# A change to a kernel

A Trainium2 kernel in Tile. Each change is traced through the code before it is run; then its result is given, and at the end why.

## The inputs

From the reference program:

~~~python
kernel_name = 'mk_decoder_preln_d1_seqx_r4_0e5453'
~~~

The reference program's inputs, by name, type and shape:

~~~text
x: float32 [8, 512, 256]
ctx_1024: float32 [8, 512, 256]
L0_attn_W_A: float32 [16, 256]
L0_attn_W_V: float32 [256, 256]
L0_attn_W_O: float32 [256, 256]
L0_attn_b_O: float32 [256]
L0_xattn_WK: float32 [256, 256]
L0_xattn_WV: float32 [256, 256]
L0_xattn_WQ: float32 [256, 256]
L0_ffn_router_w: float32 [256, 16]
L0_ffn_wg_r: float32 [16, 256, 64]
L0_ffn_wu_r: float32 [16, 256, 64]
L0_ffn_wd_r: float32 [16, 64, 256]
L0_ffn_wg_s: float32 [2, 256, 128]
L0_ffn_wu_s: float32 [2, 256, 128]
L0_ffn_wd_s: float32 [2, 128, 256]
~~~

## The kernel

This version passes the check below.

~~~python
from contextlib import ExitStack, nullcontext
import concourse.bass as bass
import concourse.tile as tile
from concourse import mybir
from concourse._compat import with_exitstack
from concourse.masks import make_causal_mask, make_identity
F32 = mybir.dt.float32
I32 = mybir.dt.int32
AF = mybir.ActivationFunctionType
ALU = mybir.AluOpType
AX = mybir.AxisListType
PSUM = bass.MemoryType.PSUM
DRAM = bass.MemoryType.DRAM
P = 128
B, S, D = 8, 512, 256
NT = S // P
KC = D // P
H, HD = 16, 16
NE = 16
MR = 64
NRT = NE * MR // P
NMT = NRT + 2
NSH = 2
GROUPS = ((0, 1, 2, 3, 4, 5), (6, 7))
XW = D + 2
FAR = float(1 << 16)
QT = 4
def n_tiles(g):
    n = (len(GROUPS[g]) * S * 2 + NE * (P - 1)) // P
    return -(-n // QT) * QT
EPS = 1e-5
ZW = P + S
HPT = 4
MASKED = -1e30
def merged(*lists):
    at = [((i + 0.5) / len(x), n, i) for n, x in enumerate(lists) for i in range(len(x))]
    return [lists[n][i] for _, n, i in sorted(at)]
def idle(n):
    return [lambda: None] * n
@with_exitstack
def decoder_layer(ctx: ExitStack, tc: tile.TileContext, x, ctxT, waT, wvT, woT, bo, wkT, xwv, wqT, wr, wg, wu, wd, out):
    nc = tc.nc
    const = ctx.enter_context(tc.tile_pool(name="const", bufs=1))
    sb = ctx.enter_context(tc.tile_pool(name="sb", bufs=2))
    small = ctx.enter_context(tc.tile_pool(name="small", bufs=4))
    dram = ctx.enter_context(tc.tile_pool(name="dram", bufs=2, space=DRAM))
    ps = ctx.enter_context(tc.tile_pool(name="ps", bufs=2, space=PSUM))
    st = [dict() for _ in range(B)]
    def load_x(b):
        st[b]["x"] = sb.tile([P, NT, D], F32, tag="x", bufs=4, name=f"x{b}")
        nc.sync.dma_start(out=st[b]["x"], in_=x[b].rearrange("(c p) d -> p c d", p=P))
    def load_ctx(b):
        st[b]["ctxT"] = sb.tile([P, KC, S], F32, tag="ctxT", bufs=1, name=f"ctxT{b}")
        nc.sync.dma_start(out=st[b]["ctxT"], in_=ctxT[b])
    load_x(0)
    ident = const.tile([P, P], F32, name="ident")
    make_identity(nc, ident)
    mask = const.tile([P, P], F32, name="mask")
    make_causal_mask(nc, mask, MASKED)
    power = const.tile([P, NT], F32, name="power")
    nc.gpsimd.memset(power, -0.5)
    rank_i = const.tile([P, NT, NE], I32, name="rank_i")
    nc.gpsimd.iota(rank_i, pattern=[[0, NT], [-1, NE]], base=NE, channel_multiplier=0)
    rank = const.tile([P, NT, NE], F32, name="rank")
    nc.vector.tensor_copy(rank, rank_i)
    ones = const.tile([P, P], F32, name="ones")
    nc.gpsimd.memset(ones, 1.0)
    before = const.tile([P, P], F32, name="before")
    nc.gpsimd.affine_select(out=before, in_=ones, compare_op=ALU.is_gt, fill=0.0, base=0, pattern=[[1, P]], channel_multiplier=-1)
    def counted(name, shape, pattern, channel):
        i = const.tile(shape, I32, name=f"{name}_i")
        nc.gpsimd.iota(i, pattern=pattern, base=0, channel_multiplier=channel)
        f = const.tile(shape, F32, name=name)
        nc.vector.tensor_copy(f, i)
        return f
    nmax = max(len(g) for g in GROUPS) * NT
    tok = counted("tok", [P, nmax], [[P, nmax]], 1)
    own = tok[:, 0:1]
    expert_no = counted("expert_no", [P, NE], [[1, NE]], 0)
    def load(name, src, shape, tag=None):
        t = sb.tile(shape, F32, tag=tag, name=name) if tag else const.tile(shape, F32, name=name)
        nc.sync.dma_start(out=t, in_=src)
        return t
    wa_sb = load("wa_sb", waT, [P, KC, H])
    wv_sb = load("wv_sb", wvT, [P, KC, D])
    wq_sb = load("wq_sb", wqT, [P, KC, D], "qT")
    wk_sb = load("wk_sb", wkT, [P, KC, D], "v2")
    load_ctx(0)
    xwv_sb = load("xwv_sb", xwv, [P, KC, D])
    load_x(1)
    wo_sb = load("wo_sb", woT, [P, KC, D])
    bo_sb = load("bo_sb", bo.partition_broadcast(P), [P, 1, D])
    wr_sb = load("wr_sb", wr, [P, KC, NE])
    wg_sb = load("wg_sb", wg[:, :, NRT * P:], [P, KC, NSH * P])
    wu_sb = load("wu_sb", wu[:, :, NRT * P:], [P, KC, NSH * P])
    wd_sb = load("wd_sb", wd[:, NRT:, :], [P, NSH, D])
    wgu_r = const.tile([P, 2, KC, NE * MR], F32, name="wgu_r")
    wdn_d = dram.tile([NE, MR, D], F32, tag="wdn_d", bufs=1, name="wdn_d")
    def load_experts():
        last = st[0]["T_ins"]
        for n, w in enumerate((wg, wu)):
            with tc.issue_after(last):
                last = nc.sync.dma_start(out=wgu_r[:, n], in_=w[:, :, :NE * MR]).ins
        for o in range(2):
            with tc.issue_after(last):
                last = nc.sync.dma_start(out=wdn_d.rearrange("(t o) m d -> o t m d", o=2)[o], in_=wd[o * MR:(o + 1) * MR, :NRT, :].rearrange("m t d -> t m d")).ins
    blank = dram.tile([P, XW], F32, tag="blank", bufs=1, name="blank")
    def load_blank():
        t = sb.tile([P, XW], F32, tag="pr", bufs=2, name="blank_sb")
        nc.gpsimd.memset(t, 0.0)
        nc.gpsimd.memset(t[:, 0:1], FAR)
        nc.sync.dma_start(out=blank, in_=t)
    grp = []
    for g, bs in enumerate(GROUPS):
        n = len(bs) * S
        first = const.tile([P, NE], F32, name=f"first{g}")
        nc.vector.tensor_scalar_mul(first, expert_no, float(n + P))
        xg = dram.tile([NE * (n + P) + P, XW], F32, tag=f"xg{g}", bufs=1, name=f"xg{g}")
        grp.append({
            "g": g, "n": n, "first": first, "xg": xg,
            "yg": dram.tile([2 * n, D], F32, tag=f"yg{g}", bufs=1, name=f"yg{g}"),
        })
    nc.vector.tensor_scalar_mul(wa_sb, wa_sb, HD ** -0.5)
    qk_sb = const.tile([P, KC, D], F32, name="qk_sb")
    def make_qk():
        for m in range(KC):
            pq = ps.tile([P, 512], F32, tag="mm", bufs=3, name=f"pqk{m}")
            for k in range(KC):
                nc.tensor.matmul(pq[:, :D], wq_sb[:, k, m * P:(m + 1) * P], wk_sb[:, k, :], start=(k == 0), stop=(k == KC - 1))
            nc.scalar.mul(qk_sb[:, m, :], pq[:, :D], D ** -0.5)
    v_bufs = [const.tile([P, NT // 2, H, 2 * HD], F32, name=f"vh{i}") for i in range(2)]
    half_i = const.tile([P, 3], I32, name="half_i")
    nc.gpsimd.iota(half_i, pattern=[[0, 3]], base=0, channel_multiplier=1)
    for i in range(2):
        nc.vector.tensor_single_scalar(half_i[:, i:i + 1], half_i[:, 2:3], 4 + i, ALU.logical_shift_right)
    half = const.tile([P, 3], F32, name="half")
    nc.vector.tensor_copy(half, half_i)
    odd, even = half[:, 0:1], half[:, 1:2]
    nc.vector.scalar_tensor_tensor(odd, half[:, 1:2], -2.0, half[:, 0:1], ALU.mult, ALU.add)
    nc.vector.tensor_scalar(even, odd, -1.0, 1.0, ALU.mult, ALU.add)
    def measured(src, c, stats):
        nc.vector.bn_stats(stats["bn"][:, c, :], src[:, c, :])
        nc.vector.bn_aggr(stats["mv"][:, c, :], stats["bn"][:, c, :])
    def new_stats(b, n):
        return {
            "bn": small.tile([P, NT, 6], F32, tag="bn", name=f"bn{n}_{b}"),
            "mv": small.tile([P, NT, 2], F32, tag="mv", name=f"mv{n}_{b}"),
            "rs": small.tile([P, NT], F32, tag="rs", name=f"rs{n}_{b}"),
        }
    def normed(b, src, stats, n, cs, into=None):
        lo, hi = cs[0], cs[-1] + 1
        ve = small.tile([P, NT], F32, tag="ve", name=f"ve{n}_{b}_{lo}")
        nc.vector.tensor_scalar_add(ve[:, lo:hi], stats["mv"][:, lo:hi, 1], EPS)
        nc.gpsimd.tensor_tensor(stats["rs"][:, lo:hi], ve[:, lo:hi], power[:, lo:hi], ALU.pow)
        got = []
        for c in cs:
            xn = into[:, c, -D:] if into is not None else sb.tile([P, D], F32, tag="xn", bufs=2, name=f"xn{n}_{b}_{c}")
            nc.vector.tensor_scalar(
                xn, src[:, c, :], stats["mv"][:, c, 0:1], stats["rs"][:, c:c + 1], ALU.subtract, ALU.mult
            )
            got.append(xn)
        return got
    def transposed(b, xns, dst, n, cs):
        w = len(cs) * P
        for k in range(KC):
            pt = ps.tile([P, 512], F32, tag="tr", bufs=2, name=f"pt{n}_{b}_{cs[0]}_{k}")
            for i, xn in enumerate(xns):
                nc.tensor.transpose(pt[:, i * P:(i + 1) * P], xn[:, k * P:(k + 1) * P], ident)
            to = dst[:, k, cs[0] * P:cs[0] * P + w]
            if k == 0:
                nc.scalar.copy(to, pt[:, :w])
            else:
                nc.vector.tensor_copy(to, pt[:, :w])
    def ln1(b, cs):
        def f():
            s = st[b]
            if cs[0] == 0:
                s["st1"] = new_stats(b, 1)
                s["xn1"] = sb.tile([P, NT, D], F32, tag="xn1", bufs=1, name=f"xn1_{b}")
            for c in cs:
                measured(s["x"], c, s["st1"])
            normed(b, s["x"], s["st1"], 1, cs, s["xn1"])
        return f
    def steps_front(b):
        s = st[b]
        steps = []
        def tr1(cs):
            def f():
                if cs[0] == 0:
                    s["xnT"] = sb.tile([P, KC, S], F32, tag="xT", bufs=4, name=f"xnT{b}")
                transposed(b, [s["xn1"][:, c, :] for c in cs], s["xnT"], 1, cs)
            return f
        steps += [tr1([0, 1]), tr1([2, 3])]
        def zsoft():
            pz = ps.tile([P, 512], F32, tag="mm", bufs=3, name=f"pz{b}")
            for k in range(KC):
                nc.tensor.matmul(pz[:H, :], wa_sb[:, k, :], s["xnT"][:, k, :], start=(k == 0), stop=(k == KC - 1))
            nm = small.tile([H, 1], F32, tag="znm", name=f"znm{b}")
            nc.vector.tensor_reduce(nm, pz[:H, :], AX.X, ALU.max, negate=True)
            zp = sb.tile([H, ZW], F32, tag="pr", bufs=2, name=f"zp{b}")
            nc.gpsimd.memset(zp[:, :P], 0.0)
            zs = small.tile([H, 1], F32, tag="zs", name=f"zs{b}")
            nc.scalar.activation(zp[:, P:], pz[:H, :], AF.Exp, bias=nm, accum_out=zs)
            zr = small.tile([H, 1], F32, tag="zr", name=f"zr{b}")
            nc.vector.reciprocal(zr, zs)
            nc.vector.tensor_scalar_mul(zp[:, P:], zp[:, P:], zr)
            zd = dram.tile([H, ZW], F32, tag="zd", name=f"zd{b}")
            nc.sync.dma_start(out=zd, in_=zp)
            s["T"] = []
            for q in range(H // HPT):
                t = sb.tile([P, HPT, S], F32, tag="T", bufs=4, name=f"T{b}_{q}")
                src = bass.AP(zd.tensor, zd.offset + q * HPT * ZW + 1, [[1, P], [ZW, HPT], [1, S]])
                s["T_ins"] = nc.sync.dma_start(out=t, in_=src).ins
                s["T"].append(t)
        steps.append(zsoft)
        def values(jp):
            def f():
                vh = v_bufs[b % 2]
                pv = ps.tile([P, 2, D], F32, tag="mm", bufs=3, name=f"pv{b}_{jp}")
                xr = sb.tile([P, KC, 2, P], F32, tag="h", bufs=3, name=f"xr{b}_{jp}")
                pair = s["xnT"][:, :, 2 * jp * P:2 * (jp + 1) * P]
                nc.scalar.copy(xr, pair.rearrange("p k (i t) -> p k i t", t=P)[:, :, :, ::-1])
                for i in range(2):
                    for k in range(KC):
                        nc.tensor.matmul(pv[:, i, :], xr[:, k, i, :], wv_sb[:, k, :], start=(k == 0), stop=(k == KC - 1))
                for o in range(2):
                    dst = vh[:, jp, o::2, :].rearrange("p h (i d) -> p h i d", d=HD)
                    src = pv.rearrange("p i (h o d) -> p h o i d", o=2, d=HD)[:, :, o]
                    if o == 0:
                        nc.scalar.copy(dst, src)
                    else:
                        nc.vector.tensor_copy(dst, src[:, :, ::-1, :])
            return f
        steps += [values(0), values(1)]
        def queries(m):
            def f():
                if m == 0:
                    s["qT"] = sb.tile([P, KC, S], F32, tag="qT", name=f"qT{b}")
                pq = ps.tile([P, 512], F32, tag="mm", bufs=3, name=f"pq{b}_{m}")
                for k in range(KC):
                    nc.tensor.matmul(pq, qk_sb[:, k, m * P:(m + 1) * P], s["ctxT"][:, k, :], start=(k == 0), stop=(k == KC - 1))
                nc.scalar.copy(s["qT"][:, m, :], pq)
            return f
        def context_values(jp):
            def f():
                if jp == 0:
                    s["v2"] = sb.tile([P, NT, D], F32, tag="v2", name=f"v2_{b}")
                pv = ps.tile([P, 2, D], F32, tag="mm", bufs=3, name=f"pv2_{b}_{jp}")
                for i in range(2):
                    j = 2 * jp + i
                    for k in range(KC):
                        nc.tensor.matmul(pv[:, i, :], s["ctxT"][:, k, j * P:(j + 1) * P], xwv_sb[:, k, :], start=(k == 0), stop=(k == KC - 1))
                nc.scalar.copy(s["v2"][:, 2 * jp:2 * jp + 2, :], pv)
                if jp == 1 and b + 1 < B:
                    load_ctx(b + 1)
            return f
        def bias():
            nc.gpsimd.tensor_tensor(s["x"], s["x"], bo_sb.to_broadcast([P, NT, D]), ALU.add)
        if b == 0:
            steps.append(make_qk)
        steps += [queries(0), queries(1), context_values(0), context_values(1), bias]
        return steps
    def loaded(G, last, engine, ap, most):
        with tc.issue_after(G[last]) if last in G else nullcontext():
            return nc.values_load_multi_w_load_instructions(
                ap, [engine], min_val=0, max_val=most, skip_runtime_bounds_check_because="one-hot sums of constants and counts of rows, bounded by them")[1]
    def steps_back(b):
        s = st[b]
        steps = []
        def conv(hh, jp):
            def f():
                if hh == 0 and jp == 0:
                    s["oT"] = sb.tile([P, KC, S], F32, tag="oT", bufs=1, name=f"oT{b}")
                if jp == 0:
                    s["pc"] = [ps.tile([P, 512], F32, tag="mm", bufs=3, name=f"pc{b}_{hh}_{o}") for o in range(2)]
                for o in range(2):
                    for g in range(4):
                        h = 8 * hh + 2 * g + o
                        nc.tensor.matmul(
                            s["pc"][o][32 * g:32 * g + 32, 2 * jp * P:],
                            v_bufs[b % 2][:, jp, h, :],
                            s["T"][h // HPT][:, h % HPT, :S - 2 * jp * P],
                            start=(jp == 0),
                            stop=(jp == NT // 2 - 1),
                        )
            return f
        def summed(hh):
            def f():
                (pe, po), to = s["pc"], s["oT"][:, hh, :]
                late, moved = (sb.tile([P, S - P], F32, tag="h", bufs=3, name=f"late{b}_{hh}_{i}") for i in range(2))
                nc.scalar.mul(to, pe, even)
                nc.scalar.mul(late, po[:, :S - P], even)
                nc.vector.scalar_tensor_tensor(late, pe[:, :S - P], odd, late, ALU.mult, ALU.add)
                nc.vector.scalar_tensor_tensor(to, po, odd, to, ALU.mult, ALU.add)
                nc.vector.stream_shuffle(moved, late, [*range(HD, 2 * HD), *range(HD)])
                nc.vector.tensor_tensor(to[:, P:], to[:, P:], moved, ALU.add)
            return f
        for hh in range(2):
            steps += [conv(hh, 0), conv(hh, 1), summed(hh)]
        def proj(cp):
            def f():
                if cp == 0:
                    s["st2"] = new_stats(b, 2)
                    s["kT"] = sb.tile([P, KC, S], F32, tag="xT", bufs=4, name=f"kT{b}")
                po = ps.tile([P, 2, D], F32, tag="mm", bufs=3, name=f"po{b}_{cp}")
                for i in range(2):
                    c = 2 * cp + i
                    for k in range(KC):
                        nc.tensor.matmul(po[:, i, :], s["oT"][:, k, c * P:(c + 1) * P], wo_sb[:, k, :], start=(k == 0), stop=(k == KC - 1))
                xs = s["x"][:, 2 * cp:2 * cp + 2, :]
                nc.vector.tensor_tensor(xs, po, xs, ALU.add)
                for c in (2 * cp, 2 * cp + 1):
                    measured(s["x"], c, s["st2"])
                s["xn2", cp] = normed(b, s["x"], s["st2"], 2, [2 * cp, 2 * cp + 1])
            return f
        def tr2(cp):
            def f():
                transposed(b, s["xn2", cp], s["kT"], 2, [2 * cp, 2 * cp + 1])
            return f
        def scores(i):
            def f():
                w = (i + 1) * P
                pc = ps.tile([P, 512], F32, tag="mm", bufs=3, name=f"psc{b}_{i}")
                for k in range(KC):
                    nc.tensor.matmul(pc[:, :w], s["qT"][:, k, i * P:w], s["kT"][:, k, :w], start=(k == 0), stop=(k == KC - 1))
                nc.vector.tensor_tensor(pc[:, w - P:w], pc[:, w - P:w], mask, ALU.add)
                nm = small.tile([P, 1], F32, tag="nm", name=f"nm{b}_{i}")
                nc.vector.tensor_reduce(nm, pc[:, :w], AX.X, ALU.max, negate=True)
                pr = sb.tile([P, ZW], F32, tag="pr", bufs=2, name=f"pr{b}_{i}")
                sm = small.tile([P, 1], F32, tag="sm", name=f"sm{b}_{i}")
                nc.scalar.activation(pr[:, :w], pc[:, :w], AF.Exp, bias=nm, accum_out=sm)
                ri = small.tile([P, 1], F32, tag="ri", name=f"ri{b}_{i}")
                nc.vector.reciprocal(ri, sm)
                s["pr", i], s["ri", i] = pr, ri
            return f
        def probsT(i):
            def f():
                w = (i + 1) * P
                pt = ps.tile([P, 512], F32, tag="tr", bufs=2, name=f"ppt{b}_{i}")
                for j in range(i + 1):
                    nc.tensor.transpose(pt[:, j * P:(j + 1) * P], s["pr", i][:, j * P:(j + 1) * P], ident)
                s["pT", i] = sb.tile([P, S], F32, tag="pT", name=f"pT{b}_{i}")
                if i % 2 == 0:
                    nc.vector.tensor_copy(s["pT", i][:, :w], pt[:, :w])
                else:
                    nc.scalar.copy(s["pT", i][:, :w], pt[:, :w])
            return f
        def attend(i):
            def f():
                pa = ps.tile([P, 512], F32, tag="mm", bufs=3, name=f"pa{b}_{i}")
                for j in range(i + 1):
                    nc.tensor.matmul(pa[:, :D], s["pT", i][:, j * P:(j + 1) * P], s["v2"][:, j, :], start=(j == 0), stop=(j == i))
                xs = s["x"][:, i, :]
                nc.vector.scalar_tensor_tensor(xs, pa[:, :D], s["ri", i], xs, ALU.mult, ALU.add)
                if i == 0:
                    s["st3"] = new_stats(b, 3)
                    s["row"] = [sb.tile([P, NT, XW], F32, tag="row", bufs=2, name=f"row{b}_{r}") for r in range(2)]
                    s["x2T"] = sb.tile([P, KC, S], F32, tag="xT", bufs=4, name=f"x2T{b}")
                measured(s["x"], i, s["st3"])
                if i % 2 == 1:
                    s["xn3", i // 2] = normed(b, s["x"], s["st3"], 3, [i - 1, i], s["row"][0])
                    nc.gpsimd.tensor_copy(s["row"][1][:, i - 1:i + 1, 2:], s["row"][0][:, i - 1:i + 1, 2:])
            return f
        def tr3(cp):
            def f():
                transposed(b, s["xn3", cp], s["x2T"], 3, [2 * cp, 2 * cp + 1])
            return f
        steps += [proj(0), proj(1), tr2(0), scores(0), scores(1), tr2(1), probsT(0), scores(2), probsT(1), attend(0), scores(3),
                  attend(1), probsT(2), attend(2), probsT(3), tr3(0), attend(3), tr3(1)]
        def router():
            pl = ps.tile([P, 512], F32, tag="mm", bufs=3, name=f"pl{b}")
            pl3 = pl[:, :NT * NE].rearrange("p (c e) -> p c e", e=NE)
            for c in range(NT):
                for k in range(KC):
                    nc.tensor.matmul(pl3[:, c, :], s["x2T"][:, k, c * P:(c + 1) * P], wr_sb[:, k, :], start=(k == 0), stop=(k == KC - 1))
            n = [0]
            def new(shape):
                n[0] += 1
                return small.tile(shape, F32, tag=f"r{n[0]}", bufs=1, name=f"r{n[0]}_{b}")
            def wide(t):
                return t.unsqueeze(2).to_broadcast([P, NT, NE])
            tt, red = nc.vector.tensor_tensor, nc.vector.tensor_reduce
            lm, sh, e, su, rc, pb = new([P, NT]), new([P, NT, NE]), new([P, NT, NE]), new([P, NT]), new([P, NT]), new([P, NT, NE])
            red(lm, pl3, AX.X, ALU.max)
            tt(sh, pl3, wide(lm), ALU.subtract)
            nc.scalar.activation(e, sh, AF.Exp)
            red(su, e, AX.X, ALU.add)
            nc.vector.reciprocal(rc, su)
            tt(pb, e, wide(rc), ALU.mult)
            one, top = [], []
            left = pb
            for r in range(2):
                mx, eq, fi, oh = new([P, NT]), new([P, NT, NE]), new([P, NT]), new([P, NT, NE])
                red(mx, left, AX.X, ALU.max)
                tt(eq, left, wide(mx), ALU.is_equal)
                tt(eq, eq, rank, ALU.mult)
                red(fi, eq, AX.X, ALU.max)
                tt(oh, eq, wide(fi), ALU.is_equal)
                one.append(oh)
                top.append(mx)
                if r == 0:
                    left = new([P, NT, NE])
                    nc.vector.scalar_tensor_tensor(left, oh, -2.0, pb, ALU.mult, ALU.add)
            ts = new([P, NT])
            tt(ts, top[0], top[1], ALU.add)
            nc.vector.tensor_scalar_add(ts, ts, 1e-9)
            tr = new([P, NT])
            nc.vector.reciprocal(tr, ts)
            for r in range(2):
                tt(s["row"][r][:, :, 1], top[r], tr, ALU.mult)
            s["oh"] = one
        def ranked():
            g, bi = where[b]
            G = grp[g]
            tt, red = nc.vector.tensor_tensor, nc.vector.tensor_reduce
            both = small.tile([P, NT, NE], F32, tag="both", bufs=1, name=f"both{b}")
            tt(both, s["oh"][0], s["oh"][1], ALU.add)
            pk = ps.tile([P, 2, NT, NE], F32, tag="mm", bufs=3, name=f"pk{b}")
            nc.tensor.matmul(pk[:, 0], before, both, start=True, stop=True)
            nc.tensor.matmul(pk[:, 1], ones, both, start=True, stop=True)
            run = small.tile([P, NT + 1, NE], F32, tag="run", bufs=2, name=f"run{b}")
            nc.vector.tensor_copy(run[:, 0], G["first"] if bi == 0 else G["run"][:, NT])
            for c in range(NT):
                tt(run[:, c + 1], run[:, c], pk[:, 1, c], ALU.add)
            G["run"] = run
            at = small.tile([P, NT, NE], F32, tag="at", bufs=1, name=f"at{b}")
            tt(at, pk[:, 0], run[:, :NT], ALU.add)
            place = small.tile([P, 2, NT], I32, tag="place", bufs=2, name=f"place{b}")
            for r in range(2):
                hit = small.tile([P, NT, NE], F32, tag="hit", bufs=2, name=f"hit{b}_{r}")
                tt(hit, s["oh"][r], at, ALU.mult)
                spot = small.tile([P, NT], F32, tag="spot", bufs=2, name=f"spot{b}_{r}")
                red(spot, hit, AX.X, ALU.add)
                nc.vector.tensor_copy(place[:, r], spot)
                nc.vector.tensor_scalar_add(s["row"][r][:, :, 0], tok[:, bi * NT:(bi + 1) * NT], float(r * G["n"]))
            s["place"] = place
            if bi == len(GROUPS[g]) - 1:
                G["tail"] = const.tile([1, NE], I32, name=f"tail{g}")
                nc.vector.tensor_copy(G["tail"], run[0:1, NT])
                r0s = loaded(G, "sp", mybir.EngineType.SP, G["tail"], NE * (G["n"] + P))
                for r0 in [NE * (G["n"] + P), *r0s]:
                    ins = nc.sync.dma_start(out=G["xg"][bass.ds(r0, P), :], in_=blank).ins
                    G["sp"] = ins
                    tc.declare_no_dep(ins, group=f"send{g}", reason="rows of different places")
                    tc.add_to_no_dep_group(f"send{g}", ins)
        def send(r):
            def f():
                g, bi = where[b]
                for c in range(NT):
                    ins = nc.gpsimd.indirect_dma_start(
                        out=grp[g]["xg"][:, :],
                        out_offset=bass.IndirectOffsetOnAxis(ap=s["place"][:, r, c:c + 1], axis=0),
                        in_=s["row"][r][:, c, :],
                        in_offset=None,
                    ).ins
                    if (bi, c, r) != (0, 0, 0):
                        tc.declare_no_dep(ins, group=f"send{g}", reason="rows of different places")
                    tc.add_to_no_dep_group(f"send{g}", ins)
            return f
        steps += [router, ranked, send(0), send(1)]
        return steps
    def steps_shared(b):
        s = st[b]
        steps = []
        def hidden(mt):
            def f():
                pg = ps.tile([P, 512], F32, tag="gu", bufs=3, name=f"pg{b}_{mt}")
                pu = ps.tile([P, 512], F32, tag="gu", bufs=3, name=f"pu{b}_{mt}")
                for w, p in ((wg_sb, pg), (wu_sb, pu)):
                    for k in range(KC):
                        nc.tensor.matmul(p, w[:, k, mt * P:(mt + 1) * P], s["x2T"][:, k, :], start=(k == 0), stop=(k == KC - 1))
                h = sb.tile([P, S], F32, tag="h", bufs=3, name=f"h{b}_{mt}")
                nc.scalar.activation(h, pg, AF.Tanh, scale=0.5)
                nc.vector.scalar_tensor_tensor(h, h, 1.0, pg, ALU.add, ALU.mult)
                nc.vector.scalar_tensor_tensor(h, h, 0.5, pu, ALU.mult, ALU.mult)
                s["h", mt] = h
            return f
        steps += [hidden(mt) for mt in range(NSH)]
        def down(cp):
            def f():
                pd = ps.tile([P, 2, D], F32, tag="gu", bufs=3, name=f"pd{b}_{cp}")
                for i in range(2):
                    c = 2 * cp + i
                    for mt in range(NSH):
                        nc.tensor.matmul(pd[:, i, :], s["h", mt][:, c * P:(c + 1) * P], wd_sb[:, mt, :], start=(mt == 0), stop=(mt == NSH - 1))
                xs = s["x"][:, 2 * cp:2 * cp + 2, :]
                nc.vector.tensor_tensor(xs, pd, xs, ALU.add)
                if cp == 1:
                    s["kept"] = dram.tile([P, NT, D], F32, tag="kept", bufs=B, name=f"kept{b}")
                    nc.sync.dma_start(out=s["kept"], in_=s["x"])
            return f
        steps += [down(cp) for cp in range(2)]
        return steps
    def tiled(g):
        G = grp[g]
        T = n_tiles(g)
        tt = nc.vector.tensor_tensor
        def new(n, shape=(P, NE), dt=F32):
            return small.tile(list(shape), dt, tag=n, bufs=1, name=f"{n}_{g}")
        def per_tile(n, of, dt=F32):
            w, out = new("held"), new(n, (P, 1), dt)
            tt(w, here, of, ALU.mult)
            nc.vector.tensor_reduce(out, w, AX.X, ALU.add)
            return out
        n = new("count")
        tt(n, G["run"][:, NT], G["first"], ALU.subtract)
        whole = new("whole", dt=I32)
        nc.vector.tensor_scalar_add(whole, n, float(P - 1))
        nc.vector.tensor_single_scalar(whole, whole, 7, ALU.logical_shift_right)
        tl = new("tl")
        nc.vector.tensor_copy(tl, whole)
        end = new("end")
        nc.vector.tensor_tensor_scan(end, ones[:, :NE], tl, 0.0, ALU.mult, ALU.add)
        begin = new("begin")
        tt(begin, end, tl, ALU.subtract)
        here = new("here")
        nc.vector.tensor_scalar(here, begin, own, None, ALU.is_le)
        nc.vector.scalar_tensor_tensor(here, end, own, here, ALU.is_gt, ALU.mult)
        past = new("past")
        nc.vector.tensor_scalar(past, begin, own, -float(P), ALU.subtract, ALU.mult)
        ex = per_tile("ex", expert_no)
        row = new("row")
        tt(row, past, G["first"], ALU.add)
        last = new("last", (P, 1))
        nc.vector.tensor_reduce(last, here, AX.X, ALU.add)
        nc.vector.tensor_scalar(last, last, -float(NE * (G["n"] + P)), float(NE * (G["n"] + P)), ALU.mult, ALU.add)
        row0 = per_tile("row0", row)
        tt(row0, row0, last, ALU.add)
        G["table"] = row0, ex
    def tabled(g):
        G = grp[g]
        T = n_tiles(g)
        pt = ps.tile([P, 512], F32, tag="tr", bufs=2, name=f"ptab{g}")
        for i, a in enumerate(G["table"]):
            nc.tensor.transpose(pt[:1, i * P:(i + 1) * P], a, ident)
        G["row0"] = const.tile([1, T], I32, name=f"row0_{g}")
        nc.vector.tensor_copy(G["row0"], pt[:1, :T])
        G["ex"] = const.tile([1, T], I32, name=f"ex{g}")
        nc.vector.tensor_copy(G["ex"], pt[:1, P:P + T])
        G["col"] = const.tile([1, T], I32, name=f"col{g}")
        nc.vector.tensor_scalar_mul(G["col"], pt[:1, P:P + T], float(MR))
    def steps_routed(g):
        G = grp[g]
        steps = []
        def fetch(q):
            def f():
                xs = sb.tile([P, QT, XW], F32, tag="T" if g else "xs", bufs=4 if g else 3, name=f"xs{g}_{q}")
                r0s = loaded(G, "sp", mybir.EngineType.SP, G["row0"][:, q * QT:(q + 1) * QT], NE * (G["n"] + P))
                for i, r0 in enumerate(r0s):
                    G["sp"] = nc.sync.dma_start(out=xs[:, i, :], in_=G["xg"][bass.ds(r0, P), :]).ins
                wdn = sb.tile([P, QT // 2, D], F32, tag="wdn", bufs=2, name=f"wdn{g}_{q}")
                es = loaded(G, "sp", mybir.EngineType.SP, G["ex"][:, q * QT:(q + 1) * QT], NE - 1)
                for i, e in enumerate(es):
                    o = i % 2 * MR
                    G["sp"] = nc.sync.dma_start(out=wdn[o:o + MR, i // 2, :], in_=wdn_d[bass.ds(e, 1), :, :].rearrange("a p f -> (a p) f")).ins
                G["xs", q], G["wdn", q] = xs, wdn
            return f
        def pick(q):
            def f():
                wgu = sb.tile([P, QT, 2, KC, MR], F32, tag="wgu", bufs=2, name=f"wgu{g}_{q}")
                es = loaded(G, "act", mybir.EngineType.Activation, G["col"][:, q * QT:(q + 1) * QT], (NE - 1) * MR)
                for i, e in enumerate(es):
                    G["act"] = nc.scalar.copy(wgu[:, i], wgu_r[:, :, :, bass.ds(e, MR)]).ins
                G["wgu", q] = wgu
            return f
        def turn(q):
            def f():
                xs = G["xs", q]
                G["to", q] = small.tile([P, QT], I32, tag="to", bufs=3, name=f"to{g}_{q}")
                nc.vector.tensor_copy(G["to", q], xs[:, :, 0])
                xT = sb.tile([P, KC, QT, P], F32, tag="xsT", name=f"xsT{g}_{q}")
                for k in range(KC):
                    pt = ps.tile([P, 512], F32, tag="tr", bufs=2, name=f"pxt{g}_{q}_{k}")
                    for i in range(QT):
                        nc.tensor.transpose(pt[:, i * P:(i + 1) * P], xs[:, i, 2 + k * P:2 + (k + 1) * P], ident)
                    to = xT[:, k].rearrange("p i t -> p (i t)")
                    if k == 0:
                        nc.scalar.copy(to, pt)
                    else:
                        nc.vector.tensor_copy(to, pt)
                G["xT", q] = xT
            return f
        def hidden(q):
            def f():
                wgu, xT = G["wgu", q], G["xT", q]
                p = ps.tile([P, 2, QT // 2, P], F32, tag="gu", bufs=3, name=f"pgu{g}_{q}")
                for n in range(2):
                    for j in range(QT // 2):
                        for k in range(KC):
                            for o in range(2):
                                i = 2 * j + o
                                nc.tensor.matmul(p[o * MR:(o + 1) * MR, n, j, :], wgu[:, i, n, k, :], xT[:, k, i, :], start=(k == 0), stop=(k == KC - 1))
                h = sb.tile([P, QT // 2, P], F32, tag="rh", bufs=2, name=f"rh{g}_{q}")
                nc.scalar.activation(h, p[:, 0], AF.Tanh, scale=0.5)
                nc.vector.scalar_tensor_tensor(h, h, 1.0, p[:, 0], ALU.add, ALU.mult)
                nc.vector.scalar_tensor_tensor(h, h, 0.5, p[:, 1], ALU.mult, ALU.mult)
                G["h", q] = h
            return f
        def down(q):
            def f():
                h, wdn = G["h", q], G["wdn", q]
                py = [ps.tile([P, QT // 2, D], F32, tag="gu", bufs=3, name=f"py{g}_{q}_{o}") for o in range(2)]
                for j in range(QT // 2):
                    for o in range(2):
                        nc.tensor.matmul(py[o][:, j, :], h[o * MR:(o + 1) * MR, j, :], wdn[o * MR:(o + 1) * MR, j, :], start=True, stop=True)
                if g == 0:
                    y = [sb.tile([P, D], F32, tag="y", bufs=5, name=f"y{g}_{q}_{i}") for i in range(QT)]
                else:
                    y = sb.tile([P, QT, D], F32, tag="xT", bufs=4, name=f"y{g}_{q}")
                    y = [y[:, i, :] for i in range(QT)]
                for o in range(2):
                    for j in range(QT // 2):
                        i = 2 * j + o
                        w = G["xs", q][:, i, 1:2]
                        if j == 0:
                            nc.scalar.mul(y[i], py[o][:, j, :], w)
                        else:
                            nc.vector.tensor_scalar_mul(y[i], py[o][:, j, :], w)
                        ins = nc.gpsimd.indirect_dma_start(
                            out=G["yg"][:, :],
                            out_offset=bass.IndirectOffsetOnAxis(ap=G["to", q][:, i:i + 1], axis=0),
                            in_=y[i],
                            in_offset=None,
                            bounds_check=2 * G["n"] - 1,
                            oob_is_err=False,
                        ).ins
                        if (q, o, j) != (0, 0, 0):
                            tc.declare_no_dep(ins, group=f"take{g}", reason="rows of different tokens")
                        tc.add_to_no_dep_group(f"take{g}", ins)
            return f
        nq = n_tiles(g) // QT
        steps += [lambda: tiled(g), lambda: tabled(g), fetch(0), fetch(1), pick(0), fetch(2)]
        if g:
            steps.append(fetch(3))
        steps.append(turn(0))
        for q in range(nq + 1):
            if q + 1 < nq:
                steps += [pick(q + 1), turn(q + 1)]
            if q < nq:
                steps.append(hidden(q))
            if q + 3 + g < nq:
                steps.append(fetch(q + 3 + g))
            if q > 0:
                steps.append(down(q - 1))
        return steps
    def steps_join(g):
        G = grp[g]
        steps = []
        def keep(bi):
            def f():
                b = GROUPS[g][bi]
                x = sb.tile([P, NT, D], F32, tag="x", bufs=4, name=f"xj{b}")
                nc.sync.dma_start(out=x, in_=st[b]["kept"])
                G["xj", bi] = x
            return f
        def take(bi):
            def f():
                y = [sb.tile([P, NT, D], F32, tag=tag, name=f"yj{GROUPS[g][bi]}_{tag}") for tag in ("qT", "v2")]
                for r in range(2):
                    rows = r * G["n"] + bi * S
                    nc.sync.dma_start(out=y[r], in_=G["yg"][rows:rows + S, :].rearrange("(c p) d -> p c d", p=P))
                G["yj", bi] = y
            return f
        def join(bi):
            def f():
                b = GROUPS[g][bi]
                x, y = G["xj", bi], G["yj", bi]
                for r in range(2):
                    nc.vector.tensor_tensor(x, x, y[r], ALU.add)
                nc.sync.dma_start(out=out[b].rearrange("(c p) d -> p c d", p=P), in_=x)
            return f
        n = len(GROUPS[g])
        return [keep(bi) for bi in range(n)], [take(bi) for bi in range(n)], [join(bi) for bi in range(n)]
    where = {b: (g, i) for g, bs in enumerate(GROUPS) for i, b in enumerate(bs)}
    early, late = steps_routed(0), steps_routed(1)
    dispatch, early = [early[0], *idle(4), *early[1:6], *idle(12)], early[6:]
    first_late = GROUPS[1][0]
    early = [early[:16], early[16:48], early[48:]]
    ln = [[ln1(b, [0, 1]), ln1(b, [2, 3])] for b in range(B)]
    for f in [*ln[0], *steps_front(0), *ln[1]]:
        f()
    for b in range(B):
        if b + 2 < B:
            load_x(b + 2)
        now = [steps_back(b)]
        if b > 0:
            now.append(steps_shared(b - 1))
        if b + 1 < B:
            now.append(steps_front(b + 1) + (ln[b + 2] if b + 2 < B else []))
        if b >= first_late:
            now.append([*(dispatch if b == first_late else []), *early[b - first_late]])
        if b == B - 1:
            router, ranked, *send = now[0][-4:]
            hidden, down = now[1][:NSH], now[1][NSH:]
            now[:2] = now[0][:-4], hidden
        for f in merged(*now):
            f()
        if b == 1:
            load_experts()
            load_blank()
    hidden, rest = (lambda x: (x[:NSH], x[NSH:]))(steps_shared(B - 1))
    keeps, takes, joins = steps_join(0)
    gap = early[-1]
    q = len(gap) // 4
    for f in [router, *down, *gap[:q], ranked, hidden[0], send[0], *gap[q:2 * q], send[1], *gap[2 * q:3 * q], late[0], hidden[1], late[1],
              *late[2:6], *gap[3 * q:], *rest]:
        f()
    keeps, takes, joins = steps_join(0)
    n = len(keeps)
    old = [keeps[0], takes[0], keeps[1], takes[1]]
    for i in range(n):
        old.append(joins[i])
        if i + 2 < n:
            old += [keeps[i + 2], takes[i + 2]]
    keeps, takes, joins = steps_join(1)
    for f in merged(late[6:], old):
        f()
    for f in [*keeps, *takes, *joins]:
        f()
_OUTS = [((B, S, D), "float32")]
def _laid_out(i):
    import numpy as np
    def rows(a):
        return a.reshape(-1, P, a.shape[-1]).transpose(1, 0, 2)
    def experts(r, s):
        return rows(np.concatenate([r.transpose(1, 0, 2).reshape(D, -1), s.transpose(1, 0, 2).reshape(D, -1)], axis=1))
    ctxT = i["ctx_1024"].reshape(B, S, KC, P).transpose(0, 3, 2, 1)
    return {
        "x": i["x"],
        "ctxT": ctxT,
        "waT": rows(i["L0_attn_W_A"].T),
        "wvT": rows(i["L0_attn_W_V"].T),
        "woT": rows(i["L0_attn_W_O"].T),
        "bo": i["L0_attn_b_O"].reshape(1, D),
        "wkT": rows(i["L0_xattn_WK"].T),
        "xwv": rows(i["L0_xattn_WV"]),
        "wqT": rows(i["L0_xattn_WQ"].T),
        "wr": rows(i["L0_ffn_router_w"]),
        "wg": experts(i["L0_ffn_wg_r"], i["L0_ffn_wg_s"]),
        "wu": experts(i["L0_ffn_wu_r"], i["L0_ffn_wu_s"]),
        "wd": rows(np.concatenate([i["L0_ffn_wd_r"].reshape(-1, D), i["L0_ffn_wd_s"].reshape(-1, D)], axis=0)),
    }
def kernel(**inputs):
    import numpy as _np
    import concourse.bacc as _bacc
    import concourse.tile as _tile
    from concourse import mybir as _mybir
    from concourse.bass_utils import run_bass_kernel_spmd as _run
    nc = _bacc.Bacc("TRN2", target_bir_lowering=False, num_devices=1)
    arrays, args = {}, []
    for name, a in _laid_out({k: _np.asarray(v) for k, v in inputs.items()}).items():
        a = _np.ascontiguousarray(a)
        arrays[f"in_{name}_dram"] = a
        args.append(nc.dram_tensor(f"in_{name}_dram", a.shape, _mybir.dt.from_np(a.dtype), kind="ExternalInput").ap())
    for i, (shape, dtype) in enumerate(_OUTS):
        dt = _mybir.dt.from_np(_np.dtype(dtype))
        args.append(nc.dram_tensor(f"out_{i}_dram", shape, dt, kind="ExternalOutput").ap())
    with _tile.TileContext(nc) as tc:
        decoder_layer(tc, *args)
    r = _run(nc, [arrays], core_ids=[0])
    return r.results[0]["out_0_dram"]
~~~

## The check

Each version is built for the chip and then run in the instruction-level simulator with its race detector on. The run must end, and the outputs must be finite and agree with the reference within bounds. A version can fail by a data race, a semaphore race, a deadlock, NaN or inf, wrong values, a read of memory that it has not written, or a refusal by the build. The simulator fills memory that was never written with NaN and refuses most reads of bytes that still belong to an earlier tile. Tile gives a tile its slot at its first write; tiles of one tag take their slots in the order in which the code first writes them, while other ready work may be reordered; a deadlock over slots is found when the kernel is built.

## Change 1, to the kernel above

~~~diff
--- before.py
+++ after.py
@@ -59,7 +59,7 @@
     make_causal_mask(nc, mask, MASKED)
     power = const.tile([P, NT], F32, name="power")
     nc.gpsimd.memset(power, -0.5)
-    rank_i = const.tile([P, NT, NE], I32, name="rank_i")
+    rank_i = sb.tile([P, NT, NE], I32, tag="h", bufs=3, name="rank_i")
     nc.gpsimd.iota(rank_i, pattern=[[0, NT], [-1, NE]], base=NE, channel_multiplier=0)
     rank = const.tile([P, NT, NE], F32, name="rank")
     nc.vector.tensor_copy(rank, rank_i)
@@ -68,14 +68,12 @@
     before = const.tile([P, P], F32, name="before")
     nc.gpsimd.affine_select(out=before, in_=ones, compare_op=ALU.is_gt, fill=0.0, base=0, pattern=[[1, P]], channel_multiplier=-1)
     def counted(name, shape, pattern, channel):
-        i = const.tile(shape, I32, name=f"{name}_i")
+        i = sb.tile(shape, I32, tag="h", bufs=3, name=f"{name}_i")
         nc.gpsimd.iota(i, pattern=pattern, base=0, channel_multiplier=channel)
         f = const.tile(shape, F32, name=name)
         nc.vector.tensor_copy(f, i)
         return f
-    nmax = max(len(g) for g in GROUPS) * NT
-    tok = counted("tok", [P, nmax], [[P, nmax]], 1)
-    own = tok[:, 0:1]
+    tok = counted("tok", [P, max(len(g) for g in GROUPS) * NT], [[S, max(len(g) for g in GROUPS)], [1, NT]], NT)
     expert_no = counted("expert_no", [P, NE], [[1, NE]], 0)
     def load(name, src, shape, tag=None):
         t = sb.tile(shape, F32, tag=tag, name=name) if tag else const.tile(shape, F32, name=name)
@@ -95,7 +93,7 @@
     wu_sb = load("wu_sb", wu[:, :, NRT * P:], [P, KC, NSH * P])
     wd_sb = load("wd_sb", wd[:, NRT:, :], [P, NSH, D])
     wgu_r = const.tile([P, 2, KC, NE * MR], F32, name="wgu_r")
-    wdn_d = dram.tile([NE, MR, D], F32, tag="wdn_d", bufs=1, name="wdn_d")
+    wdn_d = dram.tile([NE * MR, D], F32, tag="wdn_d", bufs=1, name="wdn_d")
     def load_experts():
         last = st[0]["T_ins"]
         for n, w in enumerate((wg, wu)):
@@ -103,18 +101,24 @@
                 last = nc.sync.dma_start(out=wgu_r[:, n], in_=w[:, :, :NE * MR]).ins
         for o in range(2):
             with tc.issue_after(last):
-                last = nc.sync.dma_start(out=wdn_d.rearrange("(t o) m d -> o t m d", o=2)[o], in_=wd[o * MR:(o + 1) * MR, :NRT, :].rearrange("m t d -> t m d")).ins
+                last = nc.sync.dma_start(out=wdn_d.rearrange("(t o m) d -> o t m d", o=2, m=MR)[o], in_=wd[o * MR:(o + 1) * MR, :NRT, :].rearrange("m t d -> t m d")).ins
     blank = dram.tile([P, XW], F32, tag="blank", bufs=1, name="blank")
     def load_blank():
         t = sb.tile([P, XW], F32, tag="pr", bufs=2, name="blank_sb")
         nc.gpsimd.memset(t, 0.0)
         nc.gpsimd.memset(t[:, 0:1], FAR)
         nc.sync.dma_start(out=blank, in_=t)
+    def put_blanks(g):
+        xg, n = grp[g]["xg"], grp[g]["n"]
+        nc.sync.dma_start(
+            out=bass.AP(xg.tensor, xg.offset, [[(n + P) * XW, NE + 1], [XW, P], [1, XW]]),
+            in_=bass.AP(blank.tensor, blank.offset, [[0, NE + 1], [XW, P], [1, XW]]),
+        )
     grp = []
     for g, bs in enumerate(GROUPS):
         n = len(bs) * S
         first = const.tile([P, NE], F32, name=f"first{g}")
-        nc.vector.tensor_scalar_mul(first, expert_no, float(n + P))
+        nc.vector.tensor_scalar(first, expert_no, float(n + P), float(P), ALU.mult, ALU.add)
         xg = dram.tile([NE * (n + P) + P, XW], F32, tag=f"xg{g}", bufs=1, name=f"xg{g}")
         grp.append({
             "g": g, "n": n, "first": first, "xg": xg,
@@ -129,12 +133,13 @@
                 nc.tensor.matmul(pq[:, :D], wq_sb[:, k, m * P:(m + 1) * P], wk_sb[:, k, :], start=(k == 0), stop=(k == KC - 1))
             nc.scalar.mul(qk_sb[:, m, :], pq[:, :D], D ** -0.5)
     v_bufs = [const.tile([P, NT // 2, H, 2 * HD], F32, name=f"vh{i}") for i in range(2)]
-    half_i = const.tile([P, 3], I32, name="half_i")
+    half_i = sb.tile([P, 3], I32, tag="h", bufs=3, name="half_i")
     nc.gpsimd.iota(half_i, pattern=[[0, 3]], base=0, channel_multiplier=1)
     for i in range(2):
         nc.vector.tensor_single_scalar(half_i[:, i:i + 1], half_i[:, 2:3], 4 + i, ALU.logical_shift_right)
     half = const.tile([P, 3], F32, name="half")
     nc.vector.tensor_copy(half, half_i)
+    own = half[:, 2:3]
     odd, even = half[:, 0:1], half[:, 1:2]
     nc.vector.scalar_tensor_tensor(odd, half[:, 1:2], -2.0, half[:, 0:1], ALU.mult, ALU.add)
     nc.vector.tensor_scalar(even, odd, -1.0, 1.0, ALU.mult, ALU.add)
@@ -434,15 +439,6 @@
                 nc.vector.tensor_copy(place[:, r], spot)
                 nc.vector.tensor_scalar_add(s["row"][r][:, :, 0], tok[:, bi * NT:(bi + 1) * NT], float(r * G["n"]))
             s["place"] = place
-            if bi == len(GROUPS[g]) - 1:
-                G["tail"] = const.tile([1, NE], I32, name=f"tail{g}")
-                nc.vector.tensor_copy(G["tail"], run[0:1, NT])
-                r0s = loaded(G, "sp", mybir.EngineType.SP, G["tail"], NE * (G["n"] + P))
-                for r0 in [NE * (G["n"] + P), *r0s]:
-                    ins = nc.sync.dma_start(out=G["xg"][bass.ds(r0, P), :], in_=blank).ins
-                    G["sp"] = ins
-                    tc.declare_no_dep(ins, group=f"send{g}", reason="rows of different places")
-                    tc.add_to_no_dep_group(f"send{g}", ins)
         def send(r):
             def f():
                 g, bi = where[b]
@@ -485,7 +481,7 @@
                         nc.tensor.matmul(pd[:, i, :], s["h", mt][:, c * P:(c + 1) * P], wd_sb[:, mt, :], start=(mt == 0), stop=(mt == NSH - 1))
                 xs = s["x"][:, 2 * cp:2 * cp + 2, :]
                 nc.vector.tensor_tensor(xs, pd, xs, ALU.add)
-                if cp == 1:
+                if cp == 1 and b in GROUPS[0]:
                     s["kept"] = dram.tile([P, NT, D], F32, tag="kept", bufs=B, name=f"kept{b}")
                     nc.sync.dma_start(out=s["kept"], in_=s["x"])
             return f
@@ -521,6 +517,7 @@
         ex = per_tile("ex", expert_no)
         row = new("row")
         tt(row, past, G["first"], ALU.add)
+        nc.vector.scalar_tensor_tensor(row, G["run"][:, NT], -float(P), row, ALU.add, ALU.min)
         last = new("last", (P, 1))
         nc.vector.tensor_reduce(last, here, AX.X, ALU.add)
         nc.vector.tensor_scalar(last, last, -float(NE * (G["n"] + P)), float(NE * (G["n"] + P)), ALU.mult, ALU.add)
@@ -535,8 +532,6 @@
             nc.tensor.transpose(pt[:1, i * P:(i + 1) * P], a, ident)
         G["row0"] = const.tile([1, T], I32, name=f"row0_{g}")
         nc.vector.tensor_copy(G["row0"], pt[:1, :T])
-        G["ex"] = const.tile([1, T], I32, name=f"ex{g}")
-        nc.vector.tensor_copy(G["ex"], pt[:1, P:P + T])
         G["col"] = const.tile([1, T], I32, name=f"col{g}")
         nc.vector.tensor_scalar_mul(G["col"], pt[:1, P:P + T], float(MR))
     def steps_routed(g):
@@ -548,12 +543,7 @@
                 r0s = loaded(G, "sp", mybir.EngineType.SP, G["row0"][:, q * QT:(q + 1) * QT], NE * (G["n"] + P))
                 for i, r0 in enumerate(r0s):
                     G["sp"] = nc.sync.dma_start(out=xs[:, i, :], in_=G["xg"][bass.ds(r0, P), :]).ins
-                wdn = sb.tile([P, QT // 2, D], F32, tag="wdn", bufs=2, name=f"wdn{g}_{q}")
-                es = loaded(G, "sp", mybir.EngineType.SP, G["ex"][:, q * QT:(q + 1) * QT], NE - 1)
-                for i, e in enumerate(es):
-                    o = i % 2 * MR
-                    G["sp"] = nc.sync.dma_start(out=wdn[o:o + MR, i // 2, :], in_=wdn_d[bass.ds(e, 1), :, :].rearrange("a p f -> (a p) f")).ins
-                G["xs", q], G["wdn", q] = xs, wdn
+                G["xs", q] = xs
             return f
         def pick(q):
             def f():
@@ -561,7 +551,16 @@
                 es = loaded(G, "act", mybir.EngineType.Activation, G["col"][:, q * QT:(q + 1) * QT], (NE - 1) * MR)
                 for i, e in enumerate(es):
                     G["act"] = nc.scalar.copy(wgu[:, i], wgu_r[:, :, :, bass.ds(e, MR)]).ins
-                G["wgu", q] = wgu
+                wdn = sb.tile([P, QT // 2, D], F32, tag="wdn", bufs=3, name=f"wdn{g}_{q}")
+                for eng, name, engine, i0, cols in (
+                    (nc.scalar, "act", None, 2, es[2:]),
+                    (nc.sync, "sp", mybir.EngineType.SP, 0, G["col"][:, q * QT:q * QT + 2]),
+                ):
+                    if engine is not None:
+                        cols = loaded(G, name, engine, cols, (NE - 1) * MR)
+                    for i, e in enumerate(cols):
+                        G[name] = eng.dma_start(out=wdn[i * MR:(i + 1) * MR, i0 // 2, :], in_=wdn_d[bass.ds(e, MR), :]).ins
+                G["wgu", q], G["wdn", q] = wgu, wdn
             return f
         def turn(q):
             def f():
@@ -625,7 +624,7 @@
                             oob_is_err=False,
                         ).ins
                         if (q, o, j) != (0, 0, 0):
-                            tc.declare_no_dep(ins, group=f"take{g}", reason="rows of different tokens")
+                            tc.declare_no_dep(ins, group=f"take{g}", reason="different rows, or the same values")
                         tc.add_to_no_dep_group(f"take{g}", ins)
             return f
         nq = n_tiles(g) // QT
@@ -649,7 +648,7 @@
         def keep(bi):
             def f():
                 b = GROUPS[g][bi]
-                x = sb.tile([P, NT, D], F32, tag="x", bufs=4, name=f"xj{b}")
+                x = sb.tile([P, NT, D], F32, tag=("oT", "xn1", "ctxT")[bi % 3], bufs=1, name=f"xj{b}")
                 nc.sync.dma_start(out=x, in_=st[b]["kept"])
                 G["xj", bi] = x
             return f
@@ -658,19 +657,19 @@
                 y = [sb.tile([P, NT, D], F32, tag=tag, name=f"yj{GROUPS[g][bi]}_{tag}") for tag in ("qT", "v2")]
                 for r in range(2):
                     rows = r * G["n"] + bi * S
-                    nc.sync.dma_start(out=y[r], in_=G["yg"][rows:rows + S, :].rearrange("(c p) d -> p c d", p=P))
+                    nc.sync.dma_start(out=y[r], in_=G["yg"][rows:rows + S, :].rearrange("(p c) d -> p c d", c=NT))
                 G["yj", bi] = y
             return f
         def join(bi):
             def f():
                 b = GROUPS[g][bi]
-                x, y = G["xj", bi], G["yj", bi]
+                x, y = G["xj", bi] if g == 0 else st[b]["x"], G["yj", bi]
                 for r in range(2):
                     nc.vector.tensor_tensor(x, x, y[r], ALU.add)
                 nc.sync.dma_start(out=out[b].rearrange("(c p) d -> p c d", p=P), in_=x)
             return f
         n = len(GROUPS[g])
-        return [keep(bi) for bi in range(n)], [take(bi) for bi in range(n)], [join(bi) for bi in range(n)]
+        return [keep(bi) for bi in range(n) if g == 0], [take(bi) for bi in range(n)], [join(bi) for bi in range(n)]
     where = {b: (g, i) for g, bs in enumerate(GROUPS) for i, b in enumerate(bs)}
     early, late = steps_routed(0), steps_routed(1)
     dispatch, early = [early[0], *idle(4), *early[1:6], *idle(12)], early[6:]
@@ -698,8 +697,9 @@
         if b == 1:
             load_experts()
             load_blank()
+        if b in (2, 3):
+            put_blanks(b - 2)
     hidden, rest = (lambda x: (x[:NSH], x[NSH:]))(steps_shared(B - 1))
-    keeps, takes, joins = steps_join(0)
     gap = early[-1]
     q = len(gap) // 4
     for f in [router, *down, *gap[:q], ranked, hidden[0], send[0], *gap[q:2 * q], send[1], *gap[2 * q:3 * q], late[0], hidden[1], late[1],
~~~

### Trace

1. Hunks in order.
- `rank_i`, the `counted` integers and `half_i` move from `const` to tag "h" (bufs=3).
- `tok` becomes pattern `[[S, 6], [1, NT]]` with channel NT; `own` becomes `half[:, 2:3]`.
- `wdn_d` becomes flat [1024, 256], with a new rearrange.
- `put_blanks(g)`: one DRAM-to-DRAM DMA from `blank` into `xg`, issued at b = 2, 3.
- `first` gains +P.
- The tail blanks in `ranked` go.
- `kept` is written only for group 0.
- `row` is clamped by `run[:, NT] - P`.
- `G["ex"]` goes; the `wdn` loads move from `fetch` to `pick`, bufs=3, on ACT and SP.
- The take group's reason text changes.
- `xj` takes tags "oT", "xn1", "ctxT" (bufs=1).
- `take` uses "(p c)"; `join` of group 1 uses `st[b]["x"]`; no keeps for group 1; one unused `steps_join(0)` call goes.

2. Tag "h" at the start. Four tiles (`rank_i`, `tok_i`, `expert_no_i`, `half_i`) share three slots. Each is read by a `tensor_copy` right after its iota, so `half_i` waits only for the copy of `rank_i`. No cycle. `own` is `half[:, 2]`, the partition number; `odd` and `even` overwrite columns 0 and 1 only.

3. Token numbering. `tok[p, bi*4 + c] = 512*bi + 4p + c`, 24 columns, matching 6 × 4. The row at SBUF (p, c) carries id `r*n + 512*bi + 4p + c`. `take` reads `yg[rows:rows+S]` as "(p c) d -> p c d", so `y[p, c]` is row 4p + c. That is the result for the same SBUF position, and `x`, `kept` and `out` keep "(c p)". The ids for p = 127, c = 3 reach 511, so each block is covered once.

4. `wdn_d`. The flat row is (t*2 + o)*64 + m = e*64 + m with e = 2t + o, the old expert order. `G["col"]` = 64*ex, maximum 960, and `ds(960, 64)` ends at 1024. In `pick`, ACT writes `wdn[i*64:(i+1)*64, 1]` from `es[2:]` (tiles 2, 3) and SP writes `wdn[i*64:.., 0]` from tiles 0, 1. `down` reads `wdn[o*MR:(o+1)*MR, j]` for tile 2j + o, which agrees. ACT is an HWDGE issuer and both sides are fp32, so no cast is asked for. Slots: in code order `pick(q+1)` comes before `down(q-1)`, so `wdn` q-1, q, q+1 are live: three tiles, three bufs. In the late group `pick(0)` (`late[4]`) is written before `gap[3q:]` ends. `early[6:]` has 1 + 64 steps (nq = 16), `gap` has 17, q = 4, and `gap[12:]` is hidden(14), down(13), hidden(15), down(14), down(15). Live at that point: `wdn` 13, 14, 15 of group 0, since pick(15) is gap[10]. Is a fourth slot needed?

5. Following that. The gap list: index 48 onward. Loop q adds 2 (pick, turn for q ≤ 14), hidden, fetch (q ≤ 12), down (q > 0). Offsets: turn(0) is 0; q=0 has 4 steps (1–4); q = 1..12 have 5 each (5–64 would overrun), so the count is redone: q = 1..12 gives 60 steps (5–64), q = 13 and 14 give 4 each (65–72), q = 15 gives 2 (73, 74), q = 16 gives 1 (75). Total 76, not 65; step 4's gap indices are wrong. `gap` = steps 48–75, 28 steps, q = 7, and `gap[21:]` = 69–75: pick(15), turn(15), hidden(14), down(13), hidden(15), down(14), down(15). Before `late[4]`, pick(14) (step 65) and down(12) (step 68) are written. Live `wdn`: 13, 14, then late 0 takes the third slot.

6. Next in code order is pick(15), which needs a fourth `wdn` slot; it frees when down(13) ends. down(13) needs `h` 13 (hidden(13), step 67, already written), `wdn` 13, `xs` 13, `to` 13, two "gu" banks and "y" slots. None depend on pick(15), so the scheduler can run it as ready work ahead. Does tag order block it? "gu" tiles are first written in code order: `pgu` 14 precedes `py` 13, and hidden(14) needs `wgu` 14 and `xT` 14, both already written, and an "rh" slot: `rh` 12 is freed, `rh` 13 live, so one is free. hidden(14) and down(13) proceed without pick(15). The `issue_after(G["act"])`/`G["sp"]` chains order only loads behind earlier picks and fetches; no fetch of group 0 remains after step 63. The same reordering is already demanded by `wgu` (bufs=2): 14 and late 0 are live when pick(15) waits for hidden(14). Then late pick(1) needs down(14), which is earlier in code. No cycle results.

7. Blanks and clamp. Expert e's region starts at e(n+P); its first 128 rows are blank; tokens start at `first` = e(n+P) + P and end at most at (e+1)(n+P), as a token picks an expert once. Block e = 16 is the final P rows, read by unused tiles (`last`). The destination names 17 × 128 distinct rows; the zero step is on the source only, which the Trainium skill's page "DMA: Bandwidth & Descriptors" allows. Count 300: tiles at first, first+128, then min(first+256, first+172) = first+172, ending at first+300, all written. Count 50: start first−78, inside the blank block, then 50 tokens. Count 0: no tile. No unwritten row is read. Blank rows carry FAR = 65536 > 2n−1 and are dropped by `bounds_check`.

8. Order of `xg` accesses. `put_blanks(0)` follows `load_blank` (b = 1) and is outside the no-dep group, so it is ordered against earlier sends, and later sends and fetches are tracked on the same tile. The removed block held only those blanks and an `G["sp"]` chain start; `loaded` falls back to `nullcontext`.

9. Consequence of the clamp for `yg`. With count 300, rows first+172..first+255 sit in both tile 1 and tile 2. Both scatter the same ids into `yg` through separate `indirect_dma_start` calls, and `tc.declare_no_dep(ins, group=f"take{g}")` removes the write-after-write edge for every scatter but the first. An average count is 6144/16 = 384 for group 0, so nearly every expert has count > 128 and not a multiple of 128. The skill's DMA page states that DMAs on one queue are not ordered without a semaphore wait. Is there an incidental wait? In `down`, the four scatters run in order i = 0, 2, 1, 3, each waiting for its own `y[i]` multiply; "y" has five slots, so slot reuse orders only scatters five apart. Adjacent tiles are therefore unordered writers of the same `yg` rows. The old reason, "rows of different tokens", no longer holds; equal values keep the result right but order nothing.

10. Joins. `xj` tags cycle oT, xn1, ctxT, each 4096 B per partition like the old tiles; keep(i+3) follows join(i) in code. "x" slots now hold b = 6, 7 until the end with no further "x" tile allocated. SBUF growth: one `wdn` slot, 2 KiB, less the freed `const` integers; the old `wdn` count of 2 becomes 3.

11. Weighing. Layout, bounds and slots close. The one fault is the pair of unordered scatters onto the same `yg` rows, certain for this routing. It would first be met in the early `down` steps of group 0. The forecast is a data race, with a pass possible if the detector honours the declaration.

Verdict before the run: it fails with a data race (chance of passing: 42 in 100).

### Result

The version failed with a data race.

~~~text
RaceCondition: Single-core race (core 0)
WRITE(yg0_131) without proper synchronization with prior op WRITE(yg0_131) that updates DMASW1_49 to 112, but this WRITE only waited on DMASW1_49 >= 96. Both are SDMA packets (numbered per (queue, engine) ring, over the whole run, in the order their producers registered them): prior is packet #49 on SWDGE queue 0 (qPoolDynamic) engine 1; current is packet #51 on SWDGE queue 0 (qPoolDynamic) engine 0: different SDMA engines of one queue, and nothing but a waited semaphore orders packets across engines. Remedy: wait the earlier DMA's semaphore before issuing the later one, or keep every packet o [cut]
Prior Instruction I-3692 :  PL DMACopy wait:S[DVE_49]>=883 out=[dt.float32@yg0_131_set:[[256, 6144], [1, 256]]] in=[dt.float32@y0_0_2_3683_set:[[256, 128], [1, 256]], dt.int32@to0_0_3441_set+2:[[4, 128], [1, 1]], R[Pool_val_6143_3690]] queue=qPoolDynamic mode=Copy oob_is_err=False cce_op=AluOpType.bypass single_packet=False ant_dge_precooked=False  update:S[DMASW1_49]+=16
Current Instruction I-3700 :  PL DMACopy wait:S[DVE_49]>=885 out=[dt.float32@yg0_131_set:[[256, 6144], [1, 256]]] in=[dt.float32@y0_0_3_3684_set:[[256, 128], [1, 256]], dt.int32@to0_0_3441_set+3:[[4, 128], [1, 1]], R[Pool_val_6143_3698]] queue=qPoolDynamic mode=Copy oob_is_err=False cce_op=AluOpType.bypass single_packet=False ant_dge_precooked=False  update:S[DMASW3_49]+=16
~~~

## Trying a fix

Step 9 found this: WRITE(yg0_131) by I-3692 (`y0_0_2`, `to0_0_3441` column 2) and by I-3700 (`y0_0_3`, column 3) overlap; I-3700 waited only for DMASW1_49 >= 96, not 112. Tiles ending at `run[:, NT]` remove the clamp's overlap. The remedy line is cut.

~~~diff
--- before.py
+++ after.py
@@ -514,9 +514,8 @@
         nc.vector.scalar_tensor_tensor(here, end, own, here, ALU.is_gt, ALU.mult)
         past = new("past")
-        nc.vector.tensor_scalar(past, begin, own, -float(P), ALU.subtract, ALU.mult)
+        nc.vector.tensor_scalar(past, end, own, -float(P), ALU.subtract, ALU.mult)
         ex = per_tile("ex", expert_no)
         row = new("row")
-        tt(row, past, G["first"], ALU.add)
-        nc.vector.scalar_tensor_tensor(row, G["run"][:, NT], -float(P), row, ALU.add, ALU.min)
+        tt(row, past, G["run"][:, NT], ALU.add)
         last = new("last", (P, 1))
         nc.vector.tensor_reduce(last, here, AX.X, ALU.add)
@@ -625,5 +624,5 @@
                         ).ins
                         if (q, o, j) != (0, 0, 0):
-                            tc.declare_no_dep(ins, group=f"take{g}", reason="different rows, or the same values")
+                            tc.declare_no_dep(ins, group=f"take{g}", reason="rows of different tokens")
                         tc.add_to_no_dep_group(f"take{g}", ins)
             return f
~~~

Each tile starts at `run[:, NT] - 128 * (end - own)`, so an expert's tiles are adjacent and disjoint. Count 300 starts at first-84, first+44 and first+172; at most 127 leading blanks are read, all inside the 128 written, and `bounds_check` drops them. Both groups use this code. Tile counts and space stay the same. The remaining risk is a later fault in the moved `wdn` loads or the joins, which the first race hid. Chance of passing: 84 in 100.

The patched version passed the check.

The run confirms both edits together and shows no second fault; neither was tested alone, and nothing was run on a chip. The patch cures the fault: each `yg` row again has one writer, with no wait or edge added. It gives up the clamp line and the new reason text, which orders nothing; the leading blanks and the moved loads stay. Group 1 takes the same cure through `tiled`, and the code shows no other place to mend.

## Why change 1 failed

The rule that decides the case, from the message and in agreement with the Trainium skill's "DMA: Bandwidth & Descriptors": with no drain between them, only a waited semaphore orders the writes of two DMAs that ride different SDMA engines of one queue. A declaration drops Tile's edge and orders nothing.

Before the change an expert's tiles were disjoint, and the rows past its tail were blanks carrying FAR, which `bounds_check` drops.

On a chip both copies come from the same row and expert weights, so either order likely leaves equal values (not run).

The trace in hindsight. Step 9 decided it. Step 4's "`gap` has 17, q = 4" is false; step 5 corrects it to 28 and 7 (76 steps in all). Step 5's aside that 5–64 "would overrun" is false too: those are the indices it then uses. Step 2's "Each is read by a `tensor_copy` right after its iota" fails for `half_i`, which two shifts read first; its conclusion stands. Step 8's "ordered against earlier sends" assumes dependency tracking that is not printed; the SBUF sum was not formed. The message settles step 11's doubt: the detector does not honour the declaration. The first kernel and the patched version pass with the same declaration and the same whole-`yg` output pattern, so it must go by the rows actually written. The build found no slot deadlock, which agrees with step 6.

To carry over. When a change makes tiles overlap, as a clamped last tile does, recheck every `declare_no_dep` on the scatters fed by those tiles: each destination row must still have one writer, or a waited semaphore or an explicit GpSimd drain must order its writers, since equal values do not order two DMAs.
